# A change to a kernel

A Trainium2 kernel in raw Bass. Each change is traced through the code before it is run; then its result is given, and at the end why.

## The inputs

From the reference program:

~~~python
kernel_name = 'mk_xattn_ffn_d1_seqx_r4_89e812'
~~~

The reference program's inputs, by name, type and shape:

~~~text
x: float32 [4, 512, 512]
ctx_512: float32 [4, 512, 128]
L0_xattn_Wq: float32 [128, 128]
L0_xattn_Wk: float32 [128, 128]
L0_xattn_gamma_raw: float32 []
L0_ffn_router_w: float32 [512, 32]
L0_ffn_router_bias: float32 [32]
L0_ffn_w_gate: float32 [32, 512, 256]
L0_ffn_w_up: float32 [32, 512, 256]
L0_ffn_w_down: float32 [32, 256, 512]
L0_ffn_sw_gate: float32 [512, 512]
L0_ffn_sw_up: float32 [512, 512]
L0_ffn_sw_down: float32 [512, 512]
~~~

## The kernel

This version passes the check below. Parts that the changes do not touch are left out, as marked.

~~~python
from contextlib import ExitStack
import numpy as np
import concourse.bass as bass
from concourse import mybir
F32 = mybir.dt.float32
F16 = mybir.dt.float16
ALU = mybir.AluOpType
I32 = mybir.dt.int32
ACT = mybir.ActivationFunctionType
AX = mybir.AxisListType
P = 128
HEADS = 4
# ... lines 13 to 22 left out
class Chain:
    def __init__(self, engine, sem, base=0):
        self.engine, self.sem, self.base, self.n = engine, sem, base, 0
    def done(self, instruction):
        self.n += 1
        instruction.then_inc(self.sem, 1)
    def settle(self):
        self.engine.wait_ge(self.sem, self.base + self.n)
    def step(self, instruction):
        self.done(instruction)
        self.settle()
def xattn_moe_kernel(nc, x, ctx_in, Wq, Wk, gamma_raw, router_w, router_bias, w_gate, w_up, w_down,
                     sw_gate, sw_up, sw_down, out):
    B, N, H = x.shape
# ... lines 37 to 39 left out
    RT = N // P
    KC = H // P
    IC = I // P
    TT = B * RT
    SH = SI // I
    EG = E // GROUPS
    KEEP = max(1, int(N * TOP_K_RATIO))
    LEAST = TT * TOP_EXPERTS
    PLAIN = LEAST + E // 4 + 2
    SKIP = 8
    LAST_SKIP = PLAIN + (LEAST + E - 1 - PLAIN) // SKIP * SKIP
    NT = LAST_SKIP + SKIP + 2
    XG = 4
    YS = 4
    assert PLAIN % XG == SKIP % XG + 2
# ... lines 55 to 62 left out
    assert D == P and N == 512 and H == 512 and IC == 2
    with ExitStack() as stack:
        def sb(name, shape, dt=F32):
            return stack.enter_context(nc.sbuf_tensor(name, shape, dt))
        def sem(name):
            return stack.enter_context(nc.semaphore(name))
        bank = [stack.enter_context(nc.psum_tensor(f"bank{i}", [P, 512], F32)) for i in range(8)]
        xT16 = sb("xT16", [P, 2, KC, TT * P], F16)
        route = sb("route", [P, TT, E])
        acc = sb("acc", [P, TT, H])
        before = sb("before", [P, P])
        ones = sb("ones", [P, P])
        slot_base = sb("slot_base", [P, E], I32)
        slot_basef = sb("slot_basef", [P, E])
        row_id = sb("row_id", [P, TT], I32)
        row_idf = sb("row_idf", [P, TT])
        trash = sb("trash", [P, 1], I32)
        trashf = sb("trashf", [P, 1])
        tile_no = sb("tile_no", [P, NT], I32)
        tile_nof = sb("tile_nof", [P, NT])
        j_of = sb("j_of", [P, 1], I32)
        j_off = sb("j_off", [P, 1])
        expand = sb("expand", [E, TT * E])
        chosen = sb("chosen", [P, TT, E])
# ... lines 87 to 93 stand in the diff
            "wT_ready wT_copied ctxT_ready hT_ready qk_ready qk_copied sim_ready sim_copied gamma_ready "
# ... lines 95 to 106 stand in the diff
        def gu_slot(n, part, piece):
            if isinstance(n, int):
                return gu16[:, n % WS, part, 2 * piece:2 * piece + 2, :].rearrange("p k n -> p (k n)")
            return gu16[:, bass.ds(n % WS, 1), part, 2 * piece:2 * piece + 2, :].rearrange("p a k n -> p (a k n)")
        def dn_slot(n, part):
            if isinstance(n, int):
# ... lines 113 to 115 left out
        def stage_gu(n, piece):
            if isinstance(n, int):
# ... lines 118 to 120 left out
        def stage_dn(n):
            if isinstance(n, int):
                return (stage["first_dn"][:, :, :] if n == 0 else stage["dn"][:, n % 2]).rearrange("p k h -> p (k h)")
            return stage["dn"][:, bass.ds(n % 2, 1)].rearrange("p s k h -> p (s k h)")
        def load(sp, n, parity, g, u, d):
            done = n * (16 * PIECES) - 16 * PIECES
            if not (isinstance(n, int) and n < 3):
                sp.wait_ge(S["weights_low"], done)
            if not (isinstance(n, int) and n < 2):
                sp.wait_ge(S["weights_loaded"], done)
            gu, dn = (stage["first_gu"], stage["first_dn"]) if isinstance(n, int) and n == 0 else (stage["gu"][:, parity], stage["dn"][:, parity])
            arrived = S["first_loaded"] if isinstance(n, int) and n == 0 else S["weights_loaded"]
            sp.dma_start(gu[:, :, 0, :], g.rearrange("(k p) i -> p k i", p=P)).then_inc(arrived, 16)
            sp.dma_start(gu[:, :, 1, :], u.rearrange("(k p) i -> p k i", p=P)).then_inc(arrived, 16)
            sp.dma_start(dn[:, :, :], d.rearrange("(k p) h -> p k h", p=P)).then_inc(arrived, 16)
        def convert_high(act, n):
            if isinstance(n, int) and n == 0:
# ... lines 138 to 143 left out
        def convert_low(dve, n):
            for piece in range(2):
                dve.wait_ge(S["weights_high"], PIECES * n + (piece + 1))
                nc.vector.scalar_tensor_tensor(gu_slot(n, 1, piece), stage_gu(n, piece), W_SCALE, gu_slot(n, 0, piece),
                                               ALU.mult, ALU.subtract).then_inc(S["weights_low"], 16)
            dve.wait_ge(S["weights_high"], PIECES * n + PIECES)
            nc.vector.scalar_tensor_tensor(dn_slot(n, 1), stage_dn(n), W_SCALE, dn_slot(n, 0),
                                           ALU.mult, ALU.subtract).then_inc(S["weights_low"], 16)
        phase = stack.enter_context(ExitStack())
        def sb(name, shape, dt=F32):
            return phase.enter_context(nc.sbuf_tensor(name, shape, dt))
        stage["first_gu"] = sb("first_gu", [P, KC, 2, I])
        stage["first_dn"] = sb("first_dn", [P, IC, H])
        zeros = sb("zeros", [P, H])
        w_qk = sb("w_qk", [P, 2, D])
        w_qkT = sb("w_qkT", [P, 2, D])
        gcol = sb("gcol", [P, 4])
        rw = sb("rw", [P, KC, E])
# ... lines 162 to 168 stand in the diff
        sim = sb("sim", [P, RT, N])
        adj = sb("adj", [P, RT, N])
        under = tmp = sb("under", [P, RT, N])
        xT32 = under[:, :, :].rearrange("p i (k t) -> p i k t", k=KC)
# ... lines 173 to 178 stand in the diff
        ve = sb("ve", [P, 2, RT])
        sd = sb("sd", [P, 2, RT])
# ... lines 181 to 183 left out
        coefA = sb("coefA", [P, RT])
        coefB = sb("coefB", [P, RT])
# ... lines 186 to 196 left out
        one_to_8i = sb("one_to_8i", [P, 8], I32)
# ... lines 198 to 201 left out
        missed_i = sb("missed_i", [1, 1], I32)
# ... lines 203 to 216 left out
        wsel = sb("wsel", [P, RT, E])
        wsum = sb("wsum", [P, RT])
# ... lines 219 to 226 stand in the diff
                for i, w in enumerate((Wq, Wk)):
                    sp.dma_start(w_qk[:, i, :], w).then_inc(S["small_loaded"], 16)
# ... lines 229 to 236 stand in the diff
                for b in range(B):
                    if b >= 1:
                        sp.wait_ge(S["ctxT_ready"], b)
                    sp.dma_start(ctx_sb[:, :, :], ctx_in[b].rearrange("(i p) d -> p i d", p=P)).then_inc(S["ctx_loaded"], 16)
                    if b >= 1:
                        sp.wait_ge(S["base_ready"], b * RT)
                    sp.dma_start(x_sb[:, :, :], x[b].rearrange("(i p) h -> p i h", p=P)).then_inc(S["x_loaded"], 16)
                    if b >= 1:
                        store_rows(sp, b - 1)
                load(sp, 0, 0, sw_gate[:, 0:I], sw_up[:, 0:I], sw_down[0:I, :])
                store_rows(sp, B - 1)
                sp.wait_ge(S["rows_stored"], 16 * (B + 1))
                sp.wait_ge(S["zeroed"], 16 * 3)
            @block.gpsimd
            def _(pool):
                nc.gpsimd.memset(ident[:, :], 0.0).then_inc(S["ident_zero"], 1)
                pool.wait_ge(S["ident_zero"], 1)
# ... lines 254 to 259 stand in the diff
                ch = Chain(pool, S["const_step"])
                ch.done(nc.gpsimd.memset(ones[:, :], 1.0))
                ch.done(nc.gpsimd.memset(before[:, :], 1.0))
                ch.done(nc.gpsimd.memset(expand[:, :], 1.0))
                ch.done(nc.gpsimd.iota(slot_base[:, :], [[TT * P, E]], base=1, channel_multiplier=0))
                ch.done(nc.gpsimd.iota(row_id[:, :], [[P, TT]], base=1, channel_multiplier=1))
                ch.done(nc.gpsimd.iota(trash[:, :], [[0, 1]], base=TT * P + 1, channel_multiplier=1))
                ch.done(nc.gpsimd.iota(tile_no[:, :], [[1, NT]], base=0, channel_multiplier=0))
                ch.done(nc.gpsimd.iota(j_of[:, :], [[0, 1]], base=0, channel_multiplier=1))
                ch.settle()
                ch.done(nc.gpsimd.affine_select(out=before[:, :], in_=before[:, :], compare_op=ALU.is_ge, fill=0.0, base=-1,
                                         pattern=[[1, P]], channel_multiplier=-1))
                ch.step(nc.gpsimd.affine_select(out=expand[:, :], in_=expand[:, :], compare_op=ALU.is_ge, fill=0.0, base=0,
                                         pattern=[[1, TT * E]], channel_multiplier=-TT))
                nc.gpsimd.affine_select(out=expand[:, :], in_=expand[:, :], compare_op=ALU.is_ge, fill=0.0, base=TT - 1,
                                 pattern=[[-1, TT * E]], channel_multiplier=TT).then_inc(S["pool_consts"], 1)
# ... lines 276 to 286 stand in the diff
                pe.wait_ge(S["small_loaded"], 5 * 16)
                for i in range(2):
                    nc.tensor.transpose(bank[1][:, i * D:(i + 1) * D], w_qk[:, i, :], ident[:, :]).then_inc(S["wT_ready"], 1)
                pe.wait_ge(S["wT_copied"], 1)
                def queries_keys(b):
                    pe.wait_ge(S["ctx_loaded"], b * 16 + 16)
                    for i in range(RT):
                        t = nc.tensor.transpose(bank[0][:, i * P:(i + 1) * P], ctx_sb[:, i, :], ident[:, :])
                    t.then_inc(S["ctxT_ready"], 1)
                    pe.wait_ge(S["hT_ready"], b + 1)
                    if b >= 2:
                        pe.wait_ge(S["xT32_ready"], RT * (b - 1))
                    for i in range(2):
                        nc.tensor.matmul(bank[1 + i][:, :], w_qkT[:, i, :], hT[:, :], start=True, stop=True).then_inc(S["qk_ready"], 1)
                def similarities(b):
                    pe.wait_ge(S["qk_copied"], 2 * b + 2)
                    for i in range(RT):
                        if b >= 1:
                            pe.wait_ge(S["adjT_used"], RT * (b - 1) + i + 1)
# ... lines 306 to 312 stand in the diff
                    pe.wait_ge(S["few_ready"], b + 1)
                    nc.tensor.matmul(bank[7][0:1, P:P + RT], ones_col[:, :], few[:, :], start=True, stop=True).then_inc(S["few_summed"], 1)
                    pe.wait_ge(S["sim_copied"], RT * b + RT)
                    pe.wait_ge(S["adj_ready"], RT * b + RT)
                    for i in range(RT):
                        for j in range(RT):
                            t = nc.tensor.transpose(bank[3 + i][:, j * P:(j + 1) * P], adj[:, j, i * P:(i + 1) * P], ident[:, :])
# ... lines 320 to 322 left out
                    pe.wait_ge(S["xn_ready"], b + 1)
                    for i in range(RT):
                        if i >= 2:
                            pe.wait_ge(S["xT32_ready"], RT * b + i - 1)
                        for k in range(KC):
                            t = nc.tensor.transpose(bank[1 + i % 2][:, k * P:(k + 1) * P], xn[:, i, k * P:(k + 1) * P], ident[:, :])
                        t.then_inc(S["xnT_ready"], 1)
                    if b >= 1:
                        pe.wait_ge(S["scores_ready"], b)
                    for i in range(RT):
                        pe.wait_ge(S["xT32_ready"], RT * b + i + 1)
                        for k in range(KC):
                            t = nc.tensor.matmul(bank[7][:, i * E:(i + 1) * E], xT32[:, i, k, :], rw[:, k, :],
                                                 start=(k == 0), stop=(k == KC - 1))
                    t.then_inc(S["logits_ready"], 1)
            @block.scalar
            def _(act):
                act.wait_ge(S["small_loaded"], 5 * 16)
                nc.scalar.activation(gcol[:, 1:2], gcol[:, 0:1], ACT.Sigmoid).then_inc(S["gamma_ready"], 1)
# ... lines 342 to 344 left out
                def queries_keys(b):
                    act.wait_ge(S["ctxT_ready"], b + 1)
                    nc.scalar.copy(hT[:, :], bank[0][:, :]).then_inc(S["hT_ready"], 1)
                    for i, t in enumerate((qT, kT)):
                        act.wait_ge(S["qk_ready"], 2 * b + i + 1)
                        nc.scalar.copy(t[:, :], bank[1 + i][:, :]).then_inc(S["qk_copied"], 1)
# ... lines 351 to 364 left out
                for b in range(B):
# ... lines 366 to 373 left out
                    else:
                        convert_high(act, 0)
# ... lines 376 to 381 stand in the diff
                    act.wait_ge(S["logits_ready"], b + 1)
                    nc.scalar.activation(scores[:, :, :], bank[7][:, 0:RT * E].rearrange("p (i e) -> p i e", e=E),
                                         ACT.Sigmoid).then_inc(S["scores_ready"], 1)
# ... lines 385 to 387 left out
            def _(dve):
                dve.wait_ge(S["wT_ready"], 2)
                nc.vector.tensor_copy(w_qkT[:, :, :], bank[1][:, 0:2 * D].rearrange("p (a d) -> p a d", a=2)).then_inc(S["wT_copied"], 1)
                dve.wait_ge(S["gamma_ready"], 1)
# ... lines 392 to 398 stand in the diff
                    v.tensor_scalar(ve[:, :, :], mv[:, :, :, 1], EPS, None, ALU.add).then_inc(S["var_ready"], 1)
                def inverse_std(nth):
# ... lines 401 to 403 left out
                    ch.step(v.tensor_tensor(nt[:, :], rs[:, :], rs[:, :], ALU.mult))
                    ch.step(v.tensor_tensor(nt2[:, :], nt[:, :], ve[:, 0, :], ALU.mult))
                    ch.step(v.tensor_scalar(nt[:, :], nt2[:, :], -0.5, 1.5, ALU.mult, ALU.add))
                    ch.step(v.tensor_tensor(rs[:, :], rs[:, :], nt[:, :], ALU.mult))
                def x_stats(b, tiles):
                    dve.wait_ge(S["x_loaded"], b * 16 + 16)
                    for i in tiles:
                        ch.done(v.bn_stats(x_st6[:, i, :], x_sb[:, i, :]))
# ... lines 412 to 421 left out
                def coefficients(b):
                    inverse_std(2 * b + 1)
                    ch.step(v.tensor_scalar(nt[:, :], rs[:, :], gcol[:, 2:3], None, ALU.mult))
                    ch.done(v.tensor_scalar(coefA[:, :], nt[:, :], 1.0, None, ALU.add))
                    v.scalar_tensor_tensor(coefB[:, :], nt[:, :], -1.0, mv[:, 0, :, 0], ALU.mult, ALU.mult).then_inc(S["coef_ready"], 1)
                def first_guess(b):
                    ch.done(v.tensor_scalar(slope[:, 0:DVE_TILES], sd[:, 1, 0:DVE_TILES], 1.0 / (N * DENSITY), None, ALU.mult))
                    ch.done(v.tensor_scalar(slope[:, DVE_TILES:], sd[:, 1, DVE_TILES:], -0.5 / (N * DENSITY), None, ALU.mult))
                    v.scalar_tensor_tensor(mid[:, :], sd[:, 1, :], QUANTILE, mv[:, 1, :, 0], ALU.mult, ALU.add).then_inc(S["mid_ready"], 1)
                    dve.wait_ge(S["mid_ready"], b * (STEPS + 1) + 1)
                def batch(b):
                    own, acts = slice(0, DVE_TILES), slice(DVE_TILES, RT)
                    for k in range(STEPS):
                        for i in range(DVE_TILES):
                            ch.done(v.tensor_scalar(junk[:, i, :], sim[:, i, :], mid[:, i:i + 1], 0.0, ALU.is_ge, ALU.add,
                                                    accum_out=cnt[:, i:i + 1]))
                        ch.settle()
                        ch.done(v.scalar_tensor_tensor(dlt[:, own], cnt[:, own], -WANTED, slope[:, own], ALU.add, ALU.mult))
                        dve.wait_ge(S["act_counted"], (b * STEPS + k + 1) * (RT - DVE_TILES))
                        ch.step(v.scalar_tensor_tensor(dlt[:, acts], act_cnt[:, acts], 2 * WANTED - N, slope[:, acts], ALU.add, ALU.mult))
                        v.scalar_tensor_tensor(mid[:, :], dlt[:, :], DAMPING[k], mid[:, :], ALU.mult, ALU.add).then_inc(S["mid_ready"], 1)
# ... lines 443 to 447 left out
                    for i in range(RT):
                        ch.done(v.scalar_tensor_tensor(under[:, i, :], junk[:, i, :], LOWEST, sim[:, i, :], ALU.mult, ALU.add))
# ... lines 450 to 452 left out
                    ch.step(v.tensor_scalar(rank[:, :], cnt[:, :], -1.0, float(KEEP), ALU.mult, ALU.add))
                    ch.step(v.tensor_tensor(at_rank[:, :, :], one_to_8[:, :].unsqueeze(1).to_broadcast([P, RT, 8]),
                                            rank[:, :].unsqueeze(2).to_broadcast([P, RT, 8]), ALU.is_equal))
                    v.tensor_reduce(few[:, :], at_rank[:, :, :], AX.X, ALU.add).then_inc(S["few_ready"], 1)
                    ch.step(v.tensor_tensor(top8[:, :, :], top8[:, :, :], at_rank[:, :, :], ALU.mult))
                    ch.step(v.tensor_reduce(lo[:, :], top8[:, :, :], AX.X, ALU.add))
                    dve.wait_ge(S["few_summed"], b + 1)
                    ch.step(v.tensor_reduce(missed[:, :], bank[7][0:1, P:P + RT], AX.X, ALU.add))
                    ch.step(v.tensor_scalar(missed_i[:, :], missed[:, :], -1.0, float(N), ALU.mult, ALU.add))
                    if b + 1 < B:
                        x_stats(b + 1, range(0, RT // 2))
                    with dve.If(dve.value_load(missed_i[0:1, 0:1], min_val=0, max_val=N) > 0):
# ... lines 465 to 467 left out
                        own.step(v.tensor_tensor(rng[:, :], mx[:, :], lo[:, :], ALU.subtract))
                        own.step(v.tensor_scalar(rng[:, :], rng[:, :], 0.5, None, ALU.mult))
                        per = RT + 4
                        with dve.Fori(0, BISECTIONS) as it:
                            inner = Chain(dve, S[f"fallback{b}"], it * per + own.n)
                            inner.step(v.tensor_tensor(mid[:, :], lo[:, :], rng[:, :], ALU.add))
                            for i in range(RT):
                                inner.done(v.tensor_scalar(junk[:, i, :], sim[:, i, :], mid[:, i:i + 1], 0.0, ALU.is_ge, ALU.add,
                                                           accum_out=cnt[:, i:i + 1]))
                            inner.settle()
                            inner.step(v.scalar_tensor_tensor(dlt[:, :], cnt[:, :], KEEP - 0.5, rng[:, :], ALU.is_ge, ALU.mult))
                            inner.done(v.tensor_tensor(lo[:, :], lo[:, :], dlt[:, :], ALU.add))
                            inner.step(v.tensor_scalar(rng[:, :], rng[:, :], 0.5, None, ALU.mult))
                            assert inner.n == per
                    dve.wait_ge(S["sig_ready"], b + 1)
                    for i in range(RT):
                        v.scalar_tensor_tensor(adj[:, i, :], sim[:, i, :], lo[:, i:i + 1], adj[:, i, :],
                                               ALU.is_ge, ALU.mult).then_inc(S["adj_ready"], 1)
# ... lines 486 to 489 left out
                    for i in range(RT):
                        dve.wait_ge(S["adjT_ready"], RT * b + i + 1)
# ... lines 492 to 498 stand in the diff
                    ch.settle()
                    for i in range(RT):
                        ch.done(v.bn_aggr(mv[:, 0, i, :], st6[:, i, :]))
                    ch.settle()
# ... lines 503 to 509 stand in the diff
                        if i < RT - 1:
                            ch.done(t)
                    t.then_inc(S["xn_ready"], 1)
                    dve.wait_ge(S["xn_ready"], b + 1)
                    if b + 1 < B:
                        x_variances(b + 1)
                    def low_part(i):
                        dve.wait_ge(S["xhi_ready"], RT * b + i + 1)
                        v.tensor_tensor(xT16[:, 1, :, columns(b, i)], xT32[:, i, :, :], xT16[:, 0, :, columns(b, i)],
                                        ALU.subtract).then_inc(S["xlo_ready"], 1)
                    for i in range(RT):
                        dve.wait_ge(S["xnT_ready"], RT * b + i + 1)
                        v.tensor_copy(xT32[:, i, :, :], bank[1 + i % 2][:, :].rearrange("p (k t) -> p k t", k=KC)).then_inc(S["xT32_ready"], 1)
# ... lines 523 to 530 left out
                    dve.wait_ge(S["scores_ready"], b + 1)
                    ch.step(v.tensor_tensor(sg[:, :, :], scores[:, :, :], bias[:, :].unsqueeze(1).to_broadcast([P, RT, E]), ALU.add))
# ... lines 533 to 541 left out
                    ch.step(v.tensor_tensor(gs[:, :, 0:GROUPS], t1[:, :, :], t2[:, :, :], ALU.add))
# ... lines 543 to 550 left out
                    for i in range(RT):
                        ch.done(v.tensor_tensor(masked[:, i, :].rearrange("p (g c) -> p g c", c=EG), sg[:, i, :].rearrange("p (g c) -> p g c", c=EG),
                                                gkeep[:, i, :].unsqueeze(2).to_broadcast([P, GROUPS, EG]), ALU.mult))
# ... lines 554 to 561 left out
                    ch.step(v.scalar_tensor_tensor(wsel[:, :, :], etaken[:, :, :], LOWEST / 2, scores[:, :, :], ALU.is_le, ALU.mult))
                    ch.step(v.tensor_reduce(wsum[:, :], wsel[:, :, :], AX.X, ALU.add))
                    ch.step(v.reciprocal(wsum[:, :], wsum[:, :]))
                    for i in range(RT):
                        t = v.tensor_scalar(route[:, b * RT + i, :], wsel[:, i, :], wsum[:, i:i + 1], ROUTED_SCALE, ALU.mult, ALU.mult)
                        if i < RT - 1:
                            ch.done(t)
                    t.then_inc(S["routed"], 1)
# ... lines 570 to 575 left out
        phase.close()
        stage["gu"] = sb("stage_gu", [P, 2, KC, 2, I])
        stage["dn"] = sb("stage_dn", [P, 2, IC, H])
# ... lines 579 to 586 stand in the diff
        key8 = sb("key8", [P, TT, TOP_EXPERTS])
        key8i = sb("key8i", [P, TT, TOP_EXPERTS], I32)
        match = sb("match", [P, RT, TOP_EXPERTS, E])
# ... lines 590 to 592 left out
        n_i = sb("n_i", [E, 1], I32)
        n_t = sb("n_t", [E, 1], I32)
# ... lines 595 to 598 left out
        onehot = sb("onehot", [P, QC, NT])
        steps = sb("steps", [E, 2, NT])
        pad = sb("pad", [P, NT])
        ids = sb("ids", [P, NT])
        ids_i = sb("ids_i", [P, NT], I32)
        wts = sb("wts", [P, NT])
        tile_info = sb("tile_info", [1, 4, NT], I32)
# ... lines 606 to 613 stand in the diff
        calls = [{OPEN[h] - 1: h + 1} for h in range(SH)]
        for more in range(1, AHEAD):
# ... lines 616 to 618 left out
        def info_of(engine, what, t):
            at = tile_info[0:1, what, t:t + 1] if isinstance(t, int) else tile_info[0:1, what, bass.ds(t, 1)]
            return engine.value_load(at, min_val=0, max_val=(E - 1, 1, 1, 16 * NT)[what])
        def three(out_ap, stationary, moving, chunks):
            parts = [(0, 0), (0, 1), (1, 0)]
            for c in range(chunks):
                for a, w in parts:
                    last = nc.tensor.matmul(out_ap, stationary(a, c), moving(w, c), start=(c == 0 and (a, w) == parts[0]),
                                            stop=(c == chunks - 1 and (a, w) == parts[-1]))
            return last
        with nc.Block() as block:
            @block.sync
            def _(sp):
                for h in range(1, SH):
                    c = slice(h * I, (h + 1) * I)
                    load(sp, h, h % 2, sw_gate[:, c], sw_up[:, c], sw_down[c, :])
                for e in range(AHEAD):
                    load(sp, SH + e, (SH + e) % 2, w_gate[e], w_up[e], w_down[e])
                with sp.Fori(0, TT) as g:
                    sp.wait_ge(S["added"], g + ((SH - 1) * TT + 1))
                    sp.dma_start(out[bass.ds(g * P, P), :], acc[:, bass.ds(g, 1), :].rearrange("p a h -> p (a h)")).then_inc(S["out_stored"], 16)
                with sp.Fori(AHEAD, E - 1, 2) as e:
                    for i in range(2):
                        load(sp, e + (i + SH), (AHEAD + SH + i) % 2,
                             *(w[i:][bass.ds(e, 1)].rearrange("a k n -> (a k) n") for w in (w_gate, w_up, w_down)))
            @block.gpsimd
            def _(pool):
# ... lines 646 to 655 left out
                pool.wait_ge(S["tables_ready"], 1)
                pool.wait_ge(S["rows_stored"], 16 * (B + 1))
# ... lines 658 to 664 stand in the diff
                    if t > YS:
                        pool.wait_ge(S[f"rows_added{(t - 1) % YS}"], info_of(pool, 3, t))
                        pool.sem_inc(S["rows_apart"], 1)
                    elif t >= 1:
                        pool.wait_ge(S[f"rows_added{(t - 1) % YS}"], 16)
                    if t >= 2:
                        pool.wait_ge(S[f"rows_added{(t - 2) % YS}"], (t - 2) // YS * 16 + 16)
                    pool.wait_ge(S["y_ready"], t + 1)
                    g_.indirect_dma_start(out, bass.IndirectOffsetOnAxis(ap=ids_i[:, t:t + 1], axis=0), y[:, t % YS, :], None,
                                          compute_op=ALU.add).then_inc(S[f"rows_added{t % YS}"], 16)
                for t in range(XG + 1):
                    gather(t)
                pool.wait_ge(S["out_stored"], 16 * TT)
                for t in range(PLAIN - 1):
                    gather(t + XG + 1)
                    scatter(t)
                for group in range(PLAIN, LEAST + E, SKIP):
                    with pool.If(info_of(pool, 2, group) > 0):
                        for t in range(group, min(group + SKIP, LEAST + E)):
                            with pool.If(info_of(pool, 2, t) > 0):
                                gather(t + XG)
                                scatter(t - 1)
# ... lines 687 to 692 stand in the diff
                def shared(n, s, first=False):
                    act.wait_ge(S["gu_ready"], n + 1)
                    if not first:
                        act.wait_ge(S["hid_ready"], n - 1)
                    a_.activation(silu[:, s, :], bank[GU[s]][:, 0:I], ACT.Silu, scale=1.0 / W_SCALE).then_inc(S["silu_ready"], 1)
# ... lines 698 to 700 left out
                    a_.copy(hT16[:, s, 0, :], bank[HT[s]][:, 0:I]).then_inc(S["hhi_ready"], 1)
                for h in range(SH):
# ... lines 703 to 705 left out
                            convert_high(act, calls[h][n])
                    with act.Fori(OPEN[h], TT - 1, 2) as g:
# ... lines 708 to 718 stand in the diff
                        act.wait_ge(S["tile_hid"], t - 1)
                    a_.activation(silu[:, s, :], bank[GU[s]][:, 0:I], ACT.Silu, scale=1.0 / W_SCALE).then_inc(S["tile_silu"], 1)
# ... lines 721 to 723 left out
                def hidden(t, s):
                    act.wait_ge(S["tile_hidT"], t + 1)
                    if not (isinstance(t, int) and t < 2):
                        act.wait_ge(S["tile_down"], t - 1)
                    a_.copy(hT16[:, s, 0, :], bank[HT[s]][:, 0:I]).then_inc(S["tile_hhi"], 1)
                def result(t, s, slot):
                    act.wait_ge(S["tile_down"], t + 1)
                    if not (isinstance(t, int) and t < YS):
# ... lines 732 to 743 stand in the diff
                        result(t - 1, 1 - s, (i + 1) % YS)
                for t in range(YS + 2):
                    step(t, (t + 2) % YS)
                with act.Fori(YS + 2, PLAIN - 3, YS) as t:
                    for i in range(YS):
                        step(t + i, i)
                with act.Fori(PLAIN, LAST_SKIP + 1, SKIP) as t:
                    with act.If(info_of(act, 2, t) > 0):
                        for i in range(SKIP):
                            with act.If(info_of(act, 2, t + i) > 0):
                                step(t + i, i % YS)
            @block.vector
            def _(dve):
                v = nc.vector
                ch = Chain(dve, S["dispatch_step"])
                def add_shared(n, g, s):
                    dve.wait_ge(S["down_ready"], n + 1)
                    a = acc[:, g, :] if isinstance(g, int) else acc[:, bass.ds(g, 1), :].rearrange("p a h -> p (a h)")
                    v.scalar_tensor_tensor(a, bank[DN[s]][:, :], 1.0 / W_SCALE, a, ALU.mult, ALU.add).then_inc(S["added"], 1)
                def shared(n, g, s):
                    dve.wait_ge(S["silu_ready"], n + 1)
                    if not (isinstance(n, int) and n < 2):
                        dve.wait_ge(S["hidT_ready"], n - 1)
                    v.scalar_tensor_tensor(hid[:, s, :], bank[GU[s]][:, I:2 * I], 1.0 / W_SCALE, silu[:, s, :],
                                           ALU.mult, ALU.mult).then_inc(S["hid_ready"], 1)
# ... lines 769 to 771 left out
                    v.tensor_tensor(hT16[:, s, 1, :], bank[HT[s]][:, 0:I], hT16[:, s, 0, :], ALU.subtract).then_inc(S["hlo_ready"], 1)
                def find_keys():
# ... lines 774 to 777 left out
                    ch.done(v.tensor_copy(tile_nof[:, :], tile_no[:, :]))
# ... lines 779 to 795 left out
                def find_records(b):
# ... lines 797 to 803 left out
                    v.tensor_scalar(record[:, g, :, 1], record[:, g, :, 1], 1.0 / W_SCALE, None, ALU.mult).then_inc(S["records_ready"], 1)
# ... lines 805 to 811 left out
                def find_starts():
# ... lines 813 to 815 left out
                    ch.done(v.tensor_scalar(steps[:, 0, :], tile_nof[0:E, :], st[:, 0:1], None, ALU.is_ge))
                    ch.done(v.tensor_scalar(steps[:, 1, :], tile_nof[0:E, :], st[:, 0:1], None, ALU.is_equal))
                def find_slots():
# ... lines 819 to 821 left out
                    ch.step(v.tensor_scalar(target[:, :], spread[:, :, 0], j_off[:, 0:1], 1.0, ALU.add, ALU.add))
                    ch.step(v.tensor_tensor(target[:, :], target[:, :], live[:, :], ALU.mult))
                    ch.step(v.tensor_scalar(target[:, :], target[:, :], -1.0, None, ALU.add))
                    for c in range(QC):
                        t = v.tensor_scalar(onehot[:, c, :], tile_nof[:, :], target[:, c:c + 1], None, ALU.is_equal)
# ... lines 827 to 849 left out
                ch.step(v.tensor_copy(ids[:, :], bank[6][:, 0:NT]))
                ch.done(v.tensor_copy(wts[:, :], bank[6][:, NT:2 * NT]))
                ch.step(v.tensor_scalar(pad[:, :], ids[:, :], 0.0, trashf[:, 0:1], ALU.is_le, ALU.mult))
                ch.step(v.scalar_tensor_tensor(ids[:, :], ids[:, :], -1.0, pad[:, :], ALU.add, ALU.add))
                ch.done(v.tensor_copy(ids_i[:, :], ids[:, :]))
                ch.done(v.tensor_scalar(tile_info[0:1, 0, :], bank[7][0:1, 0:NT], -1.0, None, ALU.add))
# ... lines 856 to 862 stand in the diff
                ch.step(v.tensor_copy(uses_i[:, :], uses[:, :]))
                ch.step(v.tensor_scalar(uses_i[:, :], uses_i[:, :], 2, None, ALU.arith_shift_right))
                ch.step(v.tensor_copy(uses[:, :], uses_i[:, :]))
# ... lines 866 to 875 stand in the diff
                        dve.wait_ge(S["tile_hidT"], t - 1)
                    v.scalar_tensor_tensor(hid[:, s, :], bank[GU[s]][:, I:2 * I], 1.0 / W_SCALE, silu[:, s, :],
                                           ALU.mult, ALU.mult).then_inc(S["tile_hid"], 1)
                def next_weights(t):
                    with dve.If(info_of(dve, 1, t) > 0):
                        convert_low(dve, info_of(dve, 0, t) + (SH + AHEAD))
                def hidden(t, s):
# ... lines 883 to 898 stand in the diff
                    for s in range(2):
                        step(t + s, s)
# ... lines 901 to 906 left out
            def _(pe):
# ... lines 908 to 923 left out
                def gate_up(cols, s, ws):
                    return three(bank[GU[s]][:, :], lambda a, c: xT16[:, a, c, cols], lambda w, c: gu16[:, ws, w, c, :], KC)
                def transposes(s):
                    for c in range(IC):
                        t = nc.tensor.transpose(bank[HT[s]][:, c * P:(c + 1) * P], hid[:, s, c * P:(c + 1) * P], ident[:, :])
# ... lines 929 to 932 left out
                def s_down(n, s, ws):
                    pe.wait_ge(S["hlo_ready"], n + 1)
                    three(bank[DN[s]][:, :], lambda a, c: hT16[:, s, a, c * P:(c + 1) * P], lambda w, c: dn16[:, ws, w, c, :], IC).then_inc(S["down_ready"], 1)
                def s_tile(n, cols, s, h, prev):
                    if not (isinstance(n, int) and n < 2):
                        pe.wait_ge(S["hid_ready"], n - 1)
                    gate_up(cols, s, h % WS).then_inc(S["gu_ready"], 1)
                    if not (isinstance(n, int) and n < 1):
                        if not (isinstance(n, int) and n < 3):
# ... lines 942 to 960 left out
                for a in range(2):
                    for c in range(QC):
                        nc.tensor.matmul(bank[6][:, a * NT:(a + 1) * NT], tab[:, c, :, a], onehot[:, c, :], start=(c == 0), stop=(c == QC - 1))
                nc.tensor.matmul(bank[7][0:1, 0:NT], ones[0:E, 0:1], steps[:, 0, :], start=True, stop=True)
                nc.tensor.matmul(bank[7][0:1, NT:2 * NT], ones[0:E - AHEAD, 0:1], steps[0:E - AHEAD, 1, :], start=True, stop=True)
                nc.tensor.matmul(bank[7][0:1, 2 * NT:3 * NT], ones[0:E, 0:1], steps[:, 1, :], start=True, stop=True)
                t = nc.tensor.matmul(bank[7][0:1, 3 * NT:3 * NT + 1], ones[0:E, 0:1], st[:, 1:2], start=True, stop=True)
# ... lines 968 to 988 stand in the diff
                    if not (isinstance(t, int) and t < 2):
                        pe.wait_ge(S["tile_hlo"], t - 1)
                    transposes(s).then_inc(S["tile_hidT"], 1)
                def down_of(t, s):
                    w_slot = (info_of(pe, 0, t) + SH) % WS
                    pe.wait_ge(S["tile_hlo"], t + 1)
                    if not (isinstance(t, int) and t < 2):
# ... lines 996 to 1014 stand in the diff
                    for i in range(4):
                        step(t + i, i)
# ... lines 1017 to 1024 left out
def kernel(**inputs):
# ... lines 1026 to 1031 left out
    for name in _INS:
# ... lines 1033 to 1035 left out
        args.append(nc.dram_tensor(f"in_{name}_dram", a.shape, _mybir.dt.from_np(a.dtype), kind="ExternalInput").ap())
    for i, (shape, dtype) in enumerate(_OUTS):
        dt = _mybir.dt.from_np(_np.dtype(dtype))
        args.append(nc.dram_tensor(f"out_{i}_dram", shape, dt, kind="ExternalOutput").ap())
    xattn_moe_kernel(nc, *args)
    r = _run(nc, [arrays], core_ids=[0])
    return _np.asarray(r.results[0]["out_0_dram"])[:4 * 512].reshape(4, 512, 512)
~~~

## The check

Each version is built for the chip and then run in the instruction-level simulator with its race detector on. The run must end, and the outputs must be finite and agree with the reference within bounds. A version can fail by a data race, a semaphore race, a deadlock, NaN or inf, wrong values, a read of memory that it has not written, or a refusal by the build. The simulator fills memory that was never written with NaN and refuses most reads of bytes that still belong to an earlier tile. The race detector takes semaphore waits and drains, with what follows from them, as order. Queue order serves between TensorE's matmuls and transposes, except in the row-tile case below; on another engine it does not order a compute instruction's write after an earlier compute instruction's read, whatever the distance. It also counts as data races, when nothing orders them, two engines on one PSUM bank and 32-partition quadrant, reads included; two matmuls from different row tiles of one tiling mode into one bank and quadrant; and two Pool instructions in which different Q7 cores both read or both write the same 16 partitions, the cores being counted from each operand's start partition. A wait on an engine's compute instruction covers its earlier compute instructions. Most reads of SBUF or PSUM bytes last written under another tensor's name are refused, padding included.

## Change 1, to the kernel above

~~~diff
--- before.py
+++ after.py
@@ -87,7 +87,7 @@
         ident = sb("ident", [P, P])
         gu16 = sb("gu16", [P, WS, 2, KC, 2 * I], F16)
         dn16 = sb("dn16", [P, WS, 2, IC, H], F16)
-        xrows = nc.dram_tensor("xrows", [TT * P + P, H], F32).ap()
+        xrows = nc.dram_tensor("xrows", [TT * P + P, 2 * H], F16).ap()
         table = nc.dram_tensor("table", [E * TT * P, 2], F32).ap()
         names = (
             "ident_zero consts pool_consts const_step small_loaded ctx_loaded x_loaded zeroed "
@@ -95,12 +95,12 @@
             "dve_step var_ready sqrt_ready coef_ready base_ready "
             "mid_ready act_counted few_ready few_summed fallback0 fallback1 fallback2 fallback3 "
             "sig_ready adj_ready adjT_ready adjT_used "
-            "xn_ready rows_stored xnT_ready xT32_ready xhi_ready xlo_ready logits_ready scores_ready routed "
+            "xn_ready halves_high halves_low rows_stored xnT_ready xT32_ready xhi_ready xlo_ready logits_ready scores_ready routed "
             "first_loaded weights_loaded weights_high weights_low "
             "dispatch_step cum_ready records_ready scattered table_loaded counts_ready count_copied starts_ready st_ready "
             "spread_ready onehot_ready ids_psum tables_ready "
             "gu_ready silu_ready hid_ready hidT_ready hhi_ready hlo_ready down_ready added out_stored "
-            "gathered0 gathered1 gathered2 gathered3 rowsT_ready rows_high rows_low "
+            "gathered0 gathered1 gathered2 gathered3 turned0 turned1 turned2 turned3 rows_here "
             "tile_gu tile_silu tile_hid tile_hidT tile_hhi tile_hlo tile_down y_ready "
             "rows_added0 rows_added1 rows_added2 rows_added3 rows_apart").split()
         S = {n: sem(n) for n in names}
@@ -162,7 +162,6 @@
         bias = sb("bias", [P, E])
         ctx_sb = sb("ctx_sb", [P, RT, D])
         x_sb = sb("x_sb", [P, RT, H])
-        base = sb("base", [P, RT, H])
         hT = sb("hT", [P, N])
         qT = sb("qT", [P, N])
         kT = sb("kT", [P, N])
@@ -173,6 +172,7 @@
         junk = sb("junk", [P, RT, N], mybir.dt.bfloat16)
         act_junk = sb("act_junk", [P, RT - DVE_TILES, N], mybir.dt.bfloat16)
         xn = sb("xn", [P, RT, H])
+        halves = sb("halves", [P, RT, 2, H], F16)
         st6 = sb("st6", [P, RT, 6])
         x_st6 = sb("x_st6", [P, RT, 6])
         mv = sb("mv", [P, 2, RT, 2])
@@ -219,8 +219,9 @@
         def columns(b, i):
             return slice(b * N + i * P, b * N + i * P + P)
         def store_rows(sp, b):
-            sp.wait_ge(S["xn_ready"], b + 1)
-            sp.dma_start(xrows[b * N:(b + 1) * N, :].rearrange("(i p) h -> p i h", p=P), xn[:, :, :]).then_inc(S["rows_stored"], 16)
+            sp.wait_ge(S["halves_low"], b + 1)
+            sp.dma_start(xrows[b * N:(b + 1) * N, :].rearrange("(i p) h -> p i h", p=P),
+                         halves[:, :, :, :].rearrange("p i a h -> p i (a h)")).then_inc(S["rows_stored"], 16)
         with nc.Block() as block:
             @block.sync
             def _(sp):
@@ -229,8 +230,8 @@
                 sp.dma_start(gcol[:, 0:1], gamma_raw.partition_broadcast(P)).then_inc(S["small_loaded"], 16)
                 sp.dma_start(rw[:, :, :], router_w.rearrange("(k p) e -> p k e", p=P)).then_inc(S["small_loaded"], 16)
                 sp.dma_start(bias[:, :], router_bias.partition_broadcast(P)).then_inc(S["small_loaded"], 16)
-                sp.wait_ge(S["consts"], 3)
-                sp.dma_start(xrows[TT * P:, :], zeros[:, :]).then_inc(S["rows_stored"], 16)
+                sp.wait_ge(S["consts"], 4)
+                sp.dma_start(xrows[TT * P:, :], halves[:, 0, :, :].rearrange("p a h -> p (a h)")).then_inc(S["rows_stored"], 16)
                 sp.dma_start(out[TT * P:, :], zeros[:, :]).then_inc(S["zeroed"], 16)
                 for c in range(2):
                     sp.dma_start(table.rearrange("(c p s) a -> c p (s a)", c=2, p=P)[c], zeros[:, 0:E * TT]).then_inc(S["zeroed"], 16)
@@ -254,6 +255,7 @@
                 nc.gpsimd.affine_select(out=ident[:, :], in_=ident[:, :], compare_op=ALU.not_equal, fill=1.0,
                                         base=0, pattern=[[-1, P]], channel_multiplier=1).then_inc(S["consts"], 1)
                 nc.gpsimd.memset(zeros[:, :], 0.0).then_inc(S["consts"], 1)
+                nc.gpsimd.memset(halves[:, 0, :, :], 0.0).then_inc(S["consts"], 1)
                 nc.gpsimd.memset(gs[:, :, GROUPS:], LOWEST).then_inc(S["consts"], 1)
                 nc.gpsimd.memset(ones_col[:, :], 1.0).then_inc(S["consts"], 1)
                 nc.gpsimd.iota(one_to_8i[:, :], [[1, 8]], base=1, channel_multiplier=0).then_inc(S["consts"], 1)
@@ -276,11 +278,11 @@
                 for b in range(B):
                     pool.wait_ge(S["coef_ready"], b + 1)
                     pool.wait_ge(S["x_loaded"], b * 16 + 16)
-                    if b >= 1:
-                        pool.wait_ge(S["xn_ready"], b)
-                    for i in range(RT):
-                        nc.gpsimd.tensor_scalar(base[:, i, :], x_sb[:, i, :], coefA[:, i:i + 1], coefB[:, i:i + 1],
+                    for i in range(RT):
+                        nc.gpsimd.tensor_scalar(acc[:, b * RT + i, :], x_sb[:, i, :], coefA[:, i:i + 1], coefB[:, i:i + 1],
                                                 ALU.mult, ALU.add).then_inc(S["base_ready"], 1)
+                    pool.wait_ge(S["halves_high"], b + 1)
+                    nc.gpsimd.tensor_tensor(halves[:, :, 1, :], xn[:, :, :], halves[:, :, 0, :], ALU.subtract).then_inc(S["halves_low"], 1)
             @block.tensor
             def _(pe):
                 pe.wait_ge(S["consts"], 1)
@@ -306,7 +308,7 @@
                         nc.tensor.matmul(bank[3 + i][:, :], qT[:, i * P:(i + 1) * P], kT[:, :], start=True, stop=True).then_inc(S["sim_ready"], 1)
                 queries_keys(0)
                 similarities(0)
-                pe.wait_ge(S["consts"], 5)
+                pe.wait_ge(S["consts"], 6)
                 for b in range(B):
                     if b + 1 < B:
                         queries_keys(b + 1)
@@ -376,6 +378,9 @@
                     root(2 * b + 2)
                     if b + 1 < B:
                         root(2 * b + 3)
+                    act.wait_ge(S["xn_ready"], b + 1)
+                    act.wait_ge(S["rows_stored"], 16 * b + 16)
+                    nc.scalar.copy(halves[:, :, 0, :], xn[:, :, :]).then_inc(S["halves_high"], 1)
                     for i in range(RT):
                         act.wait_ge(S["xT32_ready"], RT * b + i + 1)
                         nc.scalar.copy(xT16[:, 0, :, columns(b, i)], xT32[:, i, :, :]).then_inc(S["xhi_ready"], 1)
@@ -392,7 +397,7 @@
                 ch = Chain(dve, S["dve_step"])
                 ch.done(nc.vector.tensor_scalar(gcol[:, 2:3], gcol[:, 1:2], -1.0, 1.0, ALU.mult, ALU.add))
                 ch.step(nc.vector.tensor_scalar(gcol[:, 3:4], gcol[:, 1:2], 0.5, None, ALU.mult))
-                dve.wait_ge(S["consts"], 5)
+                dve.wait_ge(S["consts"], 6)
                 ch.step(nc.vector.tensor_copy(one_to_8[:, :], one_to_8i[:, :]))
                 v = nc.vector
                 def variances():
@@ -492,7 +497,7 @@
                         v.tensor_tensor(tmp[:, i, :], adj[:, i, :], bank[3 + i][:, :], ALU.add).then_inc(S["adjT_used"], 1)
                     dve.wait_ge(S["adjT_used"], RT * b + RT)
                     for i in range(RT):
-                        ch.done(v.scalar_tensor_tensor(acc[:, b * RT + i, :], tmp[:, i, :], gcol[:, 3:4], base[:, i, :], ALU.mult, ALU.add))
+                        ch.done(v.scalar_tensor_tensor(acc[:, b * RT + i, :], tmp[:, i, :], gcol[:, 3:4], acc[:, b * RT + i, :], ALU.mult, ALU.add))
                     ch.settle()
                     for i in range(RT):
                         ch.done(v.bn_stats(st6[:, i, :], acc[:, b * RT + i, :]))
@@ -503,7 +508,7 @@
                     variances()
                     inverse_std(2 * b + 2)
                     if b >= 1:
-                        dve.wait_ge(S["rows_stored"], 16 * b + 16)
+                        dve.wait_ge(S["halves_low"], b)
                     for i in range(RT):
                         t = v.tensor_scalar(xn[:, i, :], acc[:, b * RT + i, :], mv[:, 0, i, 0:1], rs[:, i:i + 1],
                                             ALU.subtract, ALU.mult)
@@ -579,8 +584,8 @@
         silu = sb("silu", [P, 2, I])
         hid = sb("hid", [P, 2, I])
         hT16 = sb("hT16", [P, 2, 2, I], F16)
-        xg = sb("xg", [P, XG, H])
-        xgT = sb("xgT", [P, 2, 2, KC, P], F16)
+        xg = sb("xg", [P, XG, 2 * H], F16)
+        xgT = sb("xgT", [P, XG, 2, KC, P], F16)
         y = sb("y", [P, YS, H])
         carry = sb("carry", [P, 2, TT, E])
         key = sb("key", [P, TT, E])
@@ -606,8 +611,8 @@
         in_use = sb("in_use", [1, 1])
         uses = sb("uses", [1, NT])
         uses_i = sb("uses_i", [1, NT], I32)
-        last_uses = sb("last_uses", [1, YS])
-        results = sb("results", [1, YS], I32)
+        last_uses = sb("last_uses", [1, 2 * YS])
+        results = sb("results", [1, 2 * YS], I32)
         GU, HT, DN = (0, 1), (2, 3), (4, 5)
         XB = (6, 7)
         OPEN = [6] + [2] * (SH - 1)
@@ -658,7 +663,7 @@
                 pool.wait_ge(S["zeroed"], 16 * 3)
                 def gather(t):
                     if t >= XG:
-                        pool.wait_ge(S["rowsT_ready"], t - XG + 1)
+                        pool.wait_ge(S[f"turned{t % XG}"], t // XG * 16)
                     g_.indirect_dma_start(xg[:, t % XG, :], None, xrows,
                                           bass.IndirectOffsetOnAxis(ap=ids_i[:, t:t + 1], axis=0)).then_inc(S[f"gathered{t % XG}"], 16)
                 def scatter(t):
@@ -687,6 +692,9 @@
                 landed = [pool.value_load(results[0:1, s:s + 1], min_val=16, max_val=16 * NT) for s in range(YS)]
                 for s in range(YS):
                     pool.wait_ge(S[f"rows_added{s}"], landed[s])
+                turned = [pool.value_load(results[0:1, YS + x:YS + x + 1], min_val=16, max_val=16 * NT) for x in range(XG)]
+                for x in range(XG):
+                    pool.wait_ge(S[f"turned{x}"], turned[x])
             @block.scalar
             def _(act):
                 a_ = nc.scalar
@@ -708,11 +716,12 @@
                         for s in range(2):
                             shared(g + (s + h * TT), s)
                 act.wait_ge(S["tables_ready"], 1)
-                def split_rows(t, s):
-                    act.wait_ge(S["rowsT_ready"], t + 1)
-                    if not (isinstance(t, int) and t < 2):
-                        act.wait_ge(S["tile_gu"], t - 1)
-                    a_.copy(xgT[:, s, 0, :, :], bank[XB[s]][:, :].rearrange("p (k t) -> p k t", k=KC)).then_inc(S["rows_high"], 1)
+                def turn_rows(t, x):
+                    act.wait_ge(S[f"gathered{x}"], (t - x) * (16 // XG) + 16)
+                    if not (isinstance(t, int) and t < XG):
+                        act.wait_ge(S["tile_gu"], t - XG + 1)
+                    act.sem_inc(S["rows_here"], 1)
+                    a_.dma_start_transpose(xgT[:, x, :, :, :].rearrange("p a k t -> p (a k) t"), xg[:, x, :]).then_inc(S[f"turned{x}"], 16)
                 def gates(t, s):
                     act.wait_ge(S["tile_gu"], t + 1)
                     if not (isinstance(t, int) and t < 2):
@@ -732,12 +741,12 @@
                         act.wait_ge(S[f"rows_added{slot}"], (t - slot) * (16 // YS))
                     w = wts[:, t:t + 1] if isinstance(t, int) else wts[:, bass.ds(t, 1)]
                     a_.activation(y[:, slot, :], bank[DN[s]][:, :], ACT.Identity, scale=w).then_inc(S["y_ready"], 1)
-                split_rows(0, 0)
-                split_rows(1, 1)
+                for t in range(XG - 1):
+                    turn_rows(t, t)
                 def step(t, i):
                     s = i % 2
                     gates(t, s)
-                    split_rows(t + 2, s)
+                    turn_rows(t + XG - 1, (i + 1) % XG)
                     next_weights(t)
                     hidden(t, s)
                     if not (isinstance(t, int) and t < 1):
@@ -856,7 +865,8 @@
                 ch.step(v.tensor_copy(in_use[:, :], bank[7][0:1, 3 * NT:3 * NT + 1]))
                 ch.done(v.tensor_scalar(tile_info[0:1, 2, :], tile_nof[0:1, :], in_use[0:1, 0:1], None, ALU.is_le))
                 ch.step(v.tensor_scalar(in_use[:, :], in_use[:, :], PLAIN - 1.0, None, ALU.max))
-                ch.step(v.tensor_scalar(last_uses[:, :], tile_nof[0:1, YS - 1::-1], in_use[0:1, 0:1], None, ALU.add))
+                ch.done(v.tensor_scalar(last_uses[:, 0:YS], tile_nof[0:1, YS - 1::-1], in_use[0:1, 0:1], None, ALU.add))
+                ch.step(v.tensor_scalar(last_uses[:, YS:], tile_nof[0:1, 2 * YS - 2:YS - 2:-1], in_use[0:1, 0:1], None, ALU.add))
                 ch.step(v.tensor_copy(results[:, :], last_uses[:, :]))
                 ch.step(v.tensor_scalar(results[:, :], results[:, :], 2, 4, ALU.arith_shift_right, ALU.logical_shift_left))
                 ch.step(v.tensor_scalar(uses[:, :], tile_nof[0:1, :], YS - 1.0, None, ALU.add))
@@ -866,10 +876,6 @@
                 ch.step(v.scalar_tensor_tensor(uses[:, :], uses[:, :], -1.0, bank[7][0:1, 2 * NT:3 * NT], ALU.add, ALU.add))
                 ch.done(v.tensor_scalar(tile_info[0:1, 3, :], uses[:, :], 16.0, None, ALU.mult))
                 v.tensor_copy(tile_info[0:1, 1, :], bank[7][0:1, NT:2 * NT]).then_inc(S["tables_ready"], 1)
-                def split_rows(t, s):
-                    dve.wait_ge(S["rows_high"], t + 1)
-                    v.tensor_tensor(xgT[:, s, 1, :, :], bank[XB[s]][:, :].rearrange("p (k t) -> p k t", k=KC), xgT[:, s, 0, :, :],
-                                    ALU.subtract).then_inc(S["rows_low"], 1)
                 def gates(t, s):
                     dve.wait_ge(S["tile_silu"], t + 1)
                     if not (isinstance(t, int) and t < 2):
@@ -883,16 +889,12 @@
                     dve.wait_ge(S["tile_hhi"], t + 1)
                     v.tensor_tensor(hT16[:, s, 1, :], bank[HT[s]][:, 0:I], hT16[:, s, 0, :], ALU.subtract).then_inc(S["tile_hlo"], 1)
                 dve.wait_ge(S["tables_ready"], 1)
-                split_rows(0, 0)
-                split_rows(1, 1)
                 for t in range(2):
                     gates(t, t)
-                    split_rows(t + 2, t)
                     next_weights(t)
                     hidden(t, t)
                 def step(t, s):
                     gates(t, s)
-                    split_rows(t + 2, s)
                     next_weights(t)
                     hidden(t, s)
                 with dve.Fori(2, PLAIN - 1, 2) as t:
@@ -968,21 +970,14 @@
                 t.then_inc(S["ids_psum"], 1)
                 pe.wait_ge(S["tables_ready"], 1)
                 pe.wait_ge(S["hhi_ready"], SN)
-                def rows_T(t, s, x):
-                    pe.wait_ge(S[f"gathered{x}"], (t - x) * (16 // XG) + 16)
-                    if not (isinstance(t, int) and t < 2):
-                        pe.wait_ge(S["rows_low"], t - 1)
-                    for c in range(KC):
-                        last = nc.tensor.transpose(bank[XB[s]][:, c * P:(c + 1) * P], xg[:, x, c * P:(c + 1) * P], ident[:, :])
-                    last.then_inc(S["rowsT_ready"], 1)
-                def gate_up_of(t, s):
+                def gate_up_of(t, s, x):
                     e = info_of(pe, 0, t)
                     pe.wait_ge(S["weights_low"], e * (16 * PIECES) + (SH + 1) * (16 * PIECES))
-                    pe.wait_ge(S["rows_low"], t + 1)
+                    pe.wait_ge(S[f"turned{x}"], (t - x) * (16 // XG) + 16)
                     if not (isinstance(t, int) and t < 2):
                         pe.wait_ge(S["tile_hid"], t - 1)
                     w_slot = (e + SH) % WS
-                    three(bank[GU[s]][:, :], lambda a, c: xgT[:, s, a, c, :],
+                    three(bank[GU[s]][:, :], lambda a, c: xgT[:, x, a, c, :],
                           lambda w, c: gu16[:, bass.ds(w_slot, 1), w, c, :].rearrange("p a n -> p (a n)"), KC).then_inc(S["tile_gu"], 1)
                 def hidden_T(t, s):
                     pe.wait_ge(S["tile_hid"], t + 1)
@@ -996,19 +991,15 @@
                         pe.wait_ge(S["y_ready"], t - 1)
                     three(bank[DN[s]][:, :], lambda a, c: hT16[:, s, a, c * P:(c + 1) * P],
                           lambda w, c: dn16[:, bass.ds(w_slot, 1), w, c, :].rearrange("p a n -> p (a n)"), IC).then_inc(S["tile_down"], 1)
-                rows_T(0, 0, 0)
-                rows_T(1, 1, 1)
-                gate_up_of(0, 0)
+                gate_up_of(0, 0, 0)
                 for t in range(2):
-                    rows_T(t + 2, t, t + 2)
-                    gate_up_of(t + 1, 1 - t)
+                    gate_up_of(t + 1, 1 - t, t + 1)
                     hidden_T(t, t)
                     if t:
                         down_of(t - 1, 1 - t)
                 def step(t, i):
                     s = i % 2
-                    rows_T(t + 2, s, i)
-                    gate_up_of(t + 1, 1 - s)
+                    gate_up_of(t + 1, 1 - s, (i + 3) % XG)
                     hidden_T(t, s)
                     down_of(t - 1, 1 - s)
                 with pe.Fori(2, PLAIN - 3, 4) as t:
~~~

### Trace

1. The hunks in order.
- `xrows` becomes `[TT*P+P, 2*H]` F16, which is 2048 bytes a row as before.
- Semaphores: `halves_high`, `halves_low`, `turned0..3` and `rows_here` come in; `rowsT_ready`, `rows_high` and `rows_low` go.
- `base` goes and `halves` `[P,RT,2,H]` F16 comes in the first phase.
- `store_rows` stores `halves` after `halves_low`; the trash rows are stored from `halves[:,0]` after `consts` 4.
- Pool gets one more memset counted in `consts`; the waits of PE and DVE go from 5 to 6.
- Pool writes the base into `acc`, then computes the low half.
- ACT copies the high half. DVE reads `acc` as the base, and its guard on `xn` becomes `halves_low`.
- `xg` becomes F16 `[P,XG,2*H]`, and `xgT` gets XG slots.
- `last_uses` and `results` double.
- `gather` waits on `turned`, and Pool waits on `turned` at the end.
- ACT's `split_rows` becomes `turn_rows`, a DMA transpose. DVE's `split_rows` and PE's `rows_T` go, and `gate_up_of` takes a slot `x`.

2. The `consts` count. Increments in Pool order are ident 1, `zeros` 2, `halves` 3, `gs` 4, `ones_col` 5, iota 6. SP's wait for 4 covers `zeros` and `halves`. PE's and DVE's 6 is the full count. The order holds.

3. `halves` across batches. Could ACT overwrite rows still being stored? ACT waits `rows_stored` at `16 * b + 16`. For b=0 that is the trash store, which reads the zeroed `halves[:,0]`. For b=1 it is 32, the trash store plus store 0. For b=3 it is 64, with stores 0 to 2 landed. Store b is issued only after `halves_low` b+1, which follows `halves_high` b+1, which follows that ACT wait. So no two stores share the semaphore in flight, and Pool's low write is covered through `halves_high`. All of `halves` is written before store b reads it.

4. `xn` reuse. DVE rewrites `xn` for b after `halves_low` ≥ b. That instruction read `xn` on Pool, and followed ACT's read. PE's transposes of the earlier `xn` were waited for by DVE through `xnT_ready`. Both added readers are covered.

5. `acc` as the base. Pool writes rows `b * RT + i`, distinct in every batch, so the removed `xn_ready` wait of Pool has nothing left to protect. DVE's wait on `base_ready` must lie in left-out lines 486 to 489, because the printed part shows none; the old read of `base` needed the same order at the same place. The in-place operation has identical input and output patterns. `coefA` is read by Pool before `base_ready`, as before.

6. Can the first phase lock up? Pool at batch b now stops for `halves_high` b+1. That needs `xn_ready` b+1, and `root(2 * b + 3)` before it on ACT. That root needs `x_variances(b + 1)`, which follows `xn_ready` on DVE and needs x b+1 loaded. SP loads it after `base_ready` (b+1)*RT, already given by Pool's batch b, and after `store_rows(b-1)`, which needs only `halves_low` b. For b=0 nothing precedes. There is no cycle. The next `coef_ready` is made by DVE without Pool.

7. Operands. Pool's `tensor_tensor` reads F32 and F16 in SBUF and writes F16, touching no PSUM. ACT copies SBUF to SBUF. The transpose goes out on ACT, which is HWDGE; it is 2-byte, with 128 partitions and an SBUF destination, which fits the Trainium skill's DMA page. That page also warns of silent corruption when two transposing streams are in flight. Pool's gathers carry no transpose, so ACT's queue is the only such stream.

8. Layout. The row holds a*H + h, from `"p i a h -> p i (a h)"`. The transpose's output, `"p a k t -> p (a k) t"`, has 8 blocks of 128; block a*4+k, partition p, column t should be element a*512 + k*128 + p of row t. `gate_up_of` reads `xgT[:, x, a, c, :]`, with chunk c matching `gu16`'s c. The Trainium skill does not say how a blocked transpose orders its output; the shapes fit this natural reading.

9. Slots. ACT primes tiles 0, 1, 2 in slots 0, 1, 2. `step(t, i)` has i = (t+2)%4 and turns t+3 in (i+1)%4; t=0 gives i=2, tile 3, slot 3. t=6 in the loop gives i=0, tile 9, slot 1. PLAIN%4 is 2 by the assert, so t=PLAIN gives i=0 and tile PLAIN+3, slot 1. PE takes tile t+1 in (i+3)%4: t=2, i=0 gives tile 3, slot 3. The prologue's tiles 0, 1, 2 use 0, 1, 2. PE's last loop is left out, but its old slot i for t+2 gives the same phase.

10. Ordering per slot. Turn t waits `gathered` at 16k+16 and `tile_gu` ≥ t-3, which is gate_up of t-4 finished, the last reader of that `xgT` slot. That gate_up had waited for the full `turned` count, so two transposes never share a semaphore in flight. `gather(t)` waits `t // XG * 16`, the end of turn t-4; gather 4 waits 16, gather 9 waits 32. No reader or writer of `xg` is exposed.

11. Second-phase progress. Gather 4 needs turn 0, issued right after `tables_ready`. Step T needs gather T+3, issued before scatter T-2; the scatters ahead of it go to T-3 and need y of T-3, given in ACT's step T-2. Gather T+3 itself needs turn T-1, issued in step T-4. For T=PLAIN, gather PLAIN+3 comes in the last plain trip. PE's tile 3 needs turn 3, from ACT step 0, which needs `tile_gu` 1. No mutual wait appears.

12. The end counts. With U the last step run, turns go 0 to U+3, so slot x has (U+7-x)//4. The slice `2 * YS - 2:YS - 2:-1` gives 6, 5, 4, 3, hence (U+6-x)//4. One turn, U+3, is therefore not awaited. Does it harm? Its `xg` source has landed, because ACT waited on `gathered`; no later gather takes that slot, as gather U+4 uses slot U%4; nobody reads its output. The short wait of 16k was already met before turn U+3 could be issued, since gate_up U-1 waited for it, so its meaning is single. The passing code likewise ended with gathers U+3 and U+4 not awaited by any printed line. The count is short but no access follows it.

13. Waits lost with the removed blocks. `rows_low` also ordered PE after DVE's shared work. PE still waits `tables_ready`, raised by DVE after the shared adds, since in the old text `split_rows` followed it directly with no add between. GU reuse keeps `tile_hid`; DN and HT keep `y_ready` and `tile_hlo`. Banks 6 and 7 simply fall idle.

14. Space. First phase: 8192 bytes out, 8192 in. Second: `xgT` grows 4096 bytes; the total cannot be formed. The new slices of `last_uses` are both written before the copy.

15. Weighing. No certain fault was found. The riskiest access is the DMA transpose into `xgT`, closed by `tile_gu` at `t - XG + 1` before it and `turned` after it. What remains is the block order of the transpose, and the one unawaited transpose at the end. The forecast is a pass.

Verdict before the run: it passes the check (chance of passing: 74 in 100).

### Result

The version failed with a semaphore race.

~~~text
SemaphoreRace: The program ends on core 0 but no engine of the core is ordered after these semaphore increments. Wait for each on core 0 before the program ends (a plain Pool drain also waits for Pool's own DMAs):
  semaphore $175 turned0: Activation (I-7872) (incremented it to 608)
~~~

## Trying a fix

Step 12 found it: `turned0` reaches 608, 38 increments of 16, with turn U+3 on slot 0, so U is 145. The slice's 6 makes Pool wait for (145+6)//4 = 37, or 592. The end wait needs offsets 7, 6, 5, 4 for every slot.

~~~diff
--- before.py
+++ after.py
@@ -867,5 +867,5 @@
                 ch.step(v.tensor_scalar(in_use[:, :], in_use[:, :], PLAIN - 1.0, None, ALU.max))
                 ch.done(v.tensor_scalar(last_uses[:, 0:YS], tile_nof[0:1, YS - 1::-1], in_use[0:1, 0:1], None, ALU.add))
-                ch.step(v.tensor_scalar(last_uses[:, YS:], tile_nof[0:1, 2 * YS - 2:YS - 2:-1], in_use[0:1, 0:1], None, ALU.add))
+                ch.step(v.tensor_scalar(last_uses[:, YS:], tile_nof[0:1, 2 * YS - 1:YS - 1:-1], in_use[0:1, 0:1], None, ALU.add))
                 ch.step(v.tensor_copy(results[:, :], last_uses[:, :]))
                 ch.step(v.tensor_scalar(results[:, :], results[:, :], 2, 4, ALU.arith_shift_right, ALU.logical_shift_left))
~~~

Slot x now ends at 16*((U+7-x)//4), exactly its turns over tiles 0 to U+3, so Pool's waits cover the last transpose. No wait can exceed the total: turn U+3 needs gather U+3, and Pool issues gathers up to U+4 before these waits. Sizes are unchanged. The remaining risk is the block order of the transpose, or another final check that the first message hid; a pass is likely. Chance of passing: 88 in 100.

The patched version passed the check.

The run confirms that the corrected slice removes the semaphore race, and that the forecast's other worry, the block order of the transpose, does not fail the check; the patched version was not run on a chip. The patch cures the fault: Pool waits for the last transpose of each slot. It keeps every transpose and the run-ahead of the change, and it adds order only at Pool's end.

## Why change 1 failed

The deciding rule is the message's: some engine must be ordered after every DMA's semaphore increment before the program ends, whether or not anything reads the data.

In the printed lines before the change, rows were turned by PE instructions and split by ACT and DVE instructions. None of them was a DMA on ACT's queue.

On a chip the late transpose writes an `xgT` slot that nothing reads again. Whether its increments still in flight would harm a later run was not run.

The trace in hindsight. Step 12 went wrong. It found the arithmetic exactly, "One turn, U+3, is therefore not awaited", then closed it with "The count is short but no access follows it". That tests for a data race, and its "its meaning is single" tests whether the short wait counts the right increments. Neither asks whether anything is ordered after the last increment. The check also fails a version for a semaphore race, and the end loop over `turned` exists to order just those increments, so a count one short defeats it.

The comparison with gathers U+3 and U+4 does not carry over: those are Pool's own DMAs, for which, by the message, a plain Pool drain also waits. The transposes are issued by ACT. The diff put new run-ahead DMAs on another engine's queue, which was visible before the run.

Step 15 then ranked the unawaited transpose as a residue instead of the forecast. Its other doubt, the block order left open in step 8, proved harmless in the patched version's run. The slot phases of step 9 and the order per slot of step 10 hold.

To carry over. When a change adds DMAs that run ahead of their consumers, compare the final wait of each semaphore with the last DMA issued, not the last one consumed. Treat a count one short as a failure of this check even where nothing reads the data, unless another wait orders some engine after the last increment or, for Pool's own DMAs, a plain Pool drain does.
